# A change to a kernel

A Trainium2 kernel in raw Bass for eight cores. Each change is traced through the code before it is run; then its result is given, and at the end why.

## The inputs

From the reference program:

~~~python
kernel_name = 'mk_prb_d1_jaxref_1024_9a9a9c'
def setup_inputs(seed: int = 0):
    np.random.seed(seed)
    _w = jnp.asarray
    def _L0_attn_setup():
        import jax, jax.numpy as jnp
        import numpy as np
        DIM = 1024
        NUM_HEADS = 16
        HEAD_DIM = DIM // NUM_HEADS
        SCALE = HEAD_DIM ** (-0.5)
        WINDOW = 256
        EXT = WINDOW // 2
        B, N = (4, 4096)
        def _local_attention(x, w_qkv, b_qkv, w_proj, b_proj):
            b, n, c = x.shape
            h, hd, w, e = (NUM_HEADS, HEAD_DIM, WINDOW, EXT)
            g = n // w
            kw_len = w + 2 * e
            qkv = (x @ w_qkv.T + b_qkv).reshape(b, n, 3, h, hd).transpose(2, 0, 3, 1, 4)
            q, k, v = (qkv[0], qkv[1], qkv[2])
            qw = q.reshape(b, h, g, w, hd)
            kp = jnp.pad(k, ((0, 0), (0, 0), (e, e), (0, 0)))
            vp = jnp.pad(v, ((0, 0), (0, 0), (e, e), (0, 0)))
            idx = jnp.arange(g)[:, None] * w + jnp.arange(kw_len)[None, :]
            kw = kp[:, :, idx]
            vw = vp[:, :, idx]
            dots = jnp.einsum('bhgqd,bhgkd->bhgqk', qw, kw) * SCALE
            pos = idx - e
            valid = (pos >= 0) & (pos < n)
            dots = jnp.where(valid[None, None, :, None, :], dots, -jnp.inf)
            attn = jax.nn.softmax(dots, axis=-1)
            out = jnp.einsum('bhgqk,bhgkd->bhgqd', attn, vw)
            out = out.reshape(b, h, n, hd).transpose(0, 2, 1, 3).reshape(b, n, c)
            return out @ w_proj.T + b_proj
        key = jax.random.key(seed)
        ks = jax.random.split(key, 5)
        x = jax.random.normal(ks[0], (B, N, DIM), dtype=jnp.float32)
        w_qkv = jax.random.normal(ks[1], (3 * DIM, DIM), dtype=jnp.float32) * 0.02
        b_qkv = jnp.zeros((3 * DIM,), dtype=jnp.float32)
        w_proj = jax.random.normal(ks[2], (DIM, DIM), dtype=jnp.float32) * 0.02
        b_proj = jnp.zeros((DIM,), dtype=jnp.float32)
        return {'x': x, 'w_qkv': w_qkv, 'b_qkv': b_qkv, 'w_proj': w_proj, 'b_proj': b_proj}
    _L0_attn_in = _L0_attn_setup()
    def _L0_ffn_setup():
        import jax, jax.numpy as jnp
        import numpy as np
        E, TOP_K, D, H = (8, 2, 1024, 2048)
        B, S = (2, 2048)
        key = jax.random.key(seed)
        ks = jax.random.split(key, 10)
        s = 0.02
        return {'x': jax.random.normal(ks[0], (B, S, D), dtype=jnp.float32), 'gate_w': jax.random.normal(ks[1], (E, D), dtype=jnp.float32) * s, 'gate_b': jnp.zeros((E,), dtype=jnp.float32), 'w0': jax.random.normal(ks[2], (E, H, D), dtype=jnp.float32) * s, 'b0': jnp.zeros((E, H), dtype=jnp.float32), 'w1': jax.random.normal(ks[3], (E, H, D), dtype=jnp.float32) * s, 'b1': jnp.zeros((E, H), dtype=jnp.float32), 'w2': jax.random.normal(ks[4], (E, D, H), dtype=jnp.float32) * s, 'b2': jnp.zeros((E, D), dtype=jnp.float32)}
    _L0_ffn_in = _L0_ffn_setup()
    _d = {
        "L0_attn_x": _L0_attn_in["x"],
        "L0_attn_w_qkv": _L0_attn_in["w_qkv"],
        "L0_attn_b_qkv": _L0_attn_in["b_qkv"],
        "L0_attn_w_proj": _L0_attn_in["w_proj"],
        "L0_attn_b_proj": _L0_attn_in["b_proj"],
        "L0_ffn_gate_w": _L0_ffn_in["gate_w"],
        "L0_ffn_gate_b": _L0_ffn_in["gate_b"],
        "L0_ffn_w0": _L0_ffn_in["w0"],
        "L0_ffn_b0": _L0_ffn_in["b0"],
        "L0_ffn_w1": _L0_ffn_in["w1"],
        "L0_ffn_b1": _L0_ffn_in["b1"],
        "L0_ffn_w2": _L0_ffn_in["w2"],
        "L0_ffn_b2": _L0_ffn_in["b2"],
    }
    _x0 = _d["L0_attn_x"]
    _d["L0_attn_x"] = jax.random.normal(jax.random.fold_in(jax.random.key(seed), 1), (8, 2048, 1024), dtype=_x0.dtype)
    del _x0
    return _d
~~~

## The kernel

This version passes the check below. Parts that the changes do not touch are left out, as marked.

~~~python
import numpy as np
from contextlib import ExitStack
import concourse.bass as bass
import concourse.mybir as mybir
from concourse.bass_utils import run_bass_kernel_spmd
F32 = mybir.dt.float32
BF16 = mybir.dt.bfloat16
I32 = mybir.dt.int32
U8 = mybir.dt.uint8
AF = mybir.ActivationFunctionType
ALU = mybir.AluOpType
AX = mybir.AxisListType.X
D = 1024
T = 2048
NT = 16
NP = 8
NW = 8
NE = 8
HF = 2048
NB = 39
NB1 = NB + 1
FAR = 4096
EXP_SHIFT = -10.0
KB = 1024
NCF = 128 + 128 + 64 + 16 + 8 + 8 + 1
def klist(w):
    return [kt for kt in range(2 * w - 1, 2 * w + 3) if 0 <= kt < NT]
def halves(w):
    kl = klist(w)
    return [kl[0:2], kl[2:]]
def build_order():
    o = [("LS", 0), ("LN", 0), ("LS", 1), ("LN", 1)]
    for t in range(8):
        o.append(("XT", t))
        if t + 2 < 8:
            o += [("LS", t + 2), ("LN", t + 2)]
        o.append(("V", t, 0))
    o.append(("GS",))
    for t in range(8):
# ... lines 40 to 42 left out
    fill = {u: [] for u in range(64)}
# ... lines 44 to 46 left out
            fill[p].append(("LT", p - 1))
    for i in range(4):
        fill[2 * i + 1] += [("QK", 1, i, 0), ("QK", 1, i, 1)]
        fill[i] += [("LS", 8 + i), ("LN", 8 + i)]
        fill[1 + i] += [("XT", 8 + i)]
        fill[5 + i] += [("LS", 12 + i)]
    for i in range(4):
        fill[8 + i] += [("QK", 1, 4 + i, 0), ("QK", 1, 4 + i, 1)]
    fill[8] = [("LT", 7)] + fill[8] + [("RT1",), ("V", 8, 0)]
# ... lines 56 to 62 left out
    for p in range(8):
        fill[16 + p] += [("QK", 2, p, 0), ("QK", 2, p, 1)]
        fill[32 + p] += [("QK", 3, p, 0), ("QK", 3, p, 1)]
    fill[16] += [("RT3",)]
    for i in range(4):
        fill[18 + i] += [("LN", 12 + i)]
        fill[19 + i] += [("XT", 12 + i)]
# ... lines 70 to 93 left out
ORDER = build_order()
GUSE = {}
GEV = []
# ... lines 97 to 101 left out
GCNT = [sum(1 for x in GEV[:i + 1] if x == GEV[i]) for i in range(len(GEV))]
def build_program():
    nc = bass.Bass("TRN2", target_bir_lowering=False)
    x_in = nc.dram_tensor("x", [T, D], F32, kind="ExternalInput")
    xTc_in = nc.dram_tensor("xTc", [8 * 128, 2048], F32, kind="ExternalInput")
    wv_in = nc.dram_tensor("wv", [2 * 128, 4096], F32, kind="ExternalInput")
    wqk_in = nc.dram_tensor("wqk", [8 * 128, 2048], F32, kind="ExternalInput")
    wp_in = nc.dram_tensor("wp", [128, 8192], F32, kind="ExternalInput")
    wa_in = [nc.dram_tensor(f"wa{n}", [NE * 128, 8192], F32, kind="ExternalInput") for n in range(4)]
    wb_in = [nc.dram_tensor(f"wb{n}", [NE * 128, 4096], F32, kind="ExternalInput") for n in range(4)]
    b2p_in = nc.dram_tensor("b2p", [9, D], F32, kind="ExternalInput")
    bv_in = nc.dram_tensor("bv", [D], F32, kind="ExternalInput")
    bt_in = nc.dram_tensor("bt", [128, 1024], F32, kind="ExternalInput")
    cf_in = nc.dram_tensor("cf", [128, NCF], F32, kind="ExternalInput")
    out_hbm = nc.dram_tensor("out", [T + 128, D], F32, kind="ExternalOutput")
    xn_hbm = nc.dram_tensor("xn_scratch", [T, D], BF16)
    stack = ExitStack()
    USABLE = 206 * KB
    arena = nc.alloc_sbuf_tensor("arena", [128, USABLE], U8)
    base = nc.lookup_mloc(arena).addr
    def sb(name, shape, dtype, off):
        return nc.alloc_sbuf_tensor_at(name, shape, dtype, offset=base + off)
    OTH = 152 * KB
    pos = [OTH]
    def perm(name, shape, dtype):
        n = int(np.prod(shape[1:])) * (2 if dtype == BF16 else 4)
        t = sb(name, shape, dtype, pos[0])
        pos[0] += (n + 31) // 32 * 32
        return t
# ... lines 131 to 138 left out
    id_bf = perm("id_bf", [128, 128], BF16)
# ... lines 140 to 149 left out
    CBO = pos[0]
    cb = [sb(f"cb{i}", [128, 128], F32, CBO + i * 512) for i in range(2)]
    F = sb("F", [128, 32 * 5], F32, CBO)
# ... lines 153 to 156 left out
    wv = [sb(f"wv{h}", [128, 8 * 512], BF16, 32 * KB + h * 8 * KB) for h in range(2)]
    xnT = [sb(f"xnT{i}", [128, 8 * 512], BF16, 48 * KB + i * 8 * KB) for i in range(2)]
    XSO = [64 * KB, 68 * KB, 144 * KB, 148 * KB]
    xs = [sb(f"xs{i}", [128, D], F32, XSO[i]) for i in range(4)]
    qr = [sb(f"qr{i}", [128, NP * 512], BF16, 72 * KB + i * 8 * KB) for i in range(2)]
    kr = [sb(f"kr{i}", [128, NP * 512], BF16, 88 * KB + i * 8 * KB) for i in range(2)]
    vr = [sb(f"vr{i}", [128, D], BF16, 104 * KB + i * 2 * KB) for i in range(12)]
    xTc = [sb(f"xTc{i}", [128, 8 * 256], F32, 128 * KB + i * 8 * KB) for i in range(2)]
    wp = sb("wp", [128, 8 * D], BF16, 128 * KB)
    xnr = [sb(f"xnr{i}", [128, D], BF16, OTH + 6 * KB + i * 2 * KB) for i in range(2)]
    bvb = sb("bvb", [128, D], F32, OTH + 10 * KB)
    ABO = OTH + 14 * KB
    lgT = [sb(f"lgT{i}", [8, 256], F32, ABO + 3072 + i * KB) for i in range(2)]
    RT = [sb(f"rt{i}", [128, 128], F32, ABO + i * 512) for i in range(10)]
# ... lines 171 to 174 left out
    ohb = sb("ohb", [128, 8 * 195], BF16, ABO + 2 * KB)
    exps = [sb(f"exp{i}", [128, 1024], BF16, OTH + 19 * KB + 512 + i * 2 * KB) for i in range(4)]
    ob = [sb(f"ob{i}", [128, D], F32, OTH + 27 * KB + 512 + i * 4 * KB) for i in range(2)]
    gwT = sb("gwT9", [9, T], BF16, OTH + 35 * KB + 512)
    b2p = sb("b2p", [9, D], BF16, OTH + 39 * KB + 512)
    rc = [sb(f"rc{i}", [128, 256], F32, OTH + 41 * KB + 512 + i * KB) for i in range(2)]
    aot = [sb(f"aot{i}", [128, NP * 256], BF16, OTH + 43 * KB + 512 + i * 4 * KB) for i in range(2)]
    SMO = OTH + 51 * KB + 512
    smp = [SMO]
    def small(name, shape, dtype):
        n = int(np.prod(shape[1:])) * (2 if dtype == BF16 else 4)
        t = sb(name, shape, dtype, smp[0])
        smp[0] += (n + 31) // 32 * 32
        return t
    st6 = small("st6", [128, 12], F32)
    mv = small("mv", [128, 2 * NT], F32)
    rs = small("rs", [128, NT], F32)
    nb_ = small("nb", [128, NT], F32)
    nw = small("nw", [128, 2], F32)
    g_sb = small("g_sb", [128, 8], F32)
    t16 = [small(f"t16{i}", [128, 16], F32) for i in range(5)]
    ones_f = small("ones_f", [128, 128], F32)
    e8 = [small(f"e8{i}", [128, 8], F32) for i in range(5)]
    t32 = [small(f"t32{i}", [128, 32], F32) for i in range(2)]
    thr = small("thr", [128, 16], F32)
    lraw = small("lraw", [128, 128], F32)
    tls = sb("tls", [128, 195], F32, OTH + 51 * KB + 512 + 1344)
    assert smp[0] <= OTH + 54 * KB, smp[0] - OTH
    D0A, D1A = base, base + 72 * KB
    wex = sb("wex", [128, 64 * KB], BF16, 0)
# ... lines 205 to 221 left out
    ps01 = nc.alloc_psum_tensor("ps01", [128, 1024], F32)
    ps23 = nc.alloc_psum_tensor("ps23", [128, 1024], F32)
    psav = [nc.alloc_psum_tensor(f"psav{i}", [128, 512], F32) for i in range(2)]
    psg = [nc.alloc_psum_tensor(f"psg{i}", [128, 512], F32) for i in range(2)]
# ... lines 226 to 228 left out
    def sem(name):
        return stack.enter_context(nc.semaphore(name))
    d_cf = sem("d_cf")
    d_bvb = sem("d_bvb")
    d_x = [sem(f"d_x{i}") for i in range(4)]
    d_xn = [sem(f"d_xn{i}") for i in range(2)]
    d_xT = [sem(f"d_xT{i}") for i in range(2)]
    d_xres = [sem(f"d_xres{i}") for i in range(2)]
    d_o = [sem(f"d_o{i}") for i in range(2)]
    d_bt = sem("d_bt")
    d_wv = [sem(f"d_wv{i}") for i in range(2)]
    d_qk = [sem(f"d_qk{i}") for i in range(NP)]
# ... lines 241 to 248 left out
    s_av = sem("s_av")
# ... lines 250 to 255 left out
    s_st = sem("s_st")
    s_gd = sem("s_gd")
# ... lines 258 to 272 left out
    NH = 4 * NB
    def ghead(t, it):
        i = GUSE[it]
        if i >= 2:
            t.wait_ge(s_gd if GEV[i - 2] == "D" else s_ga, GCNT[i - 2])
        return psg[i % 2]
    def gbank(it):
        return psg[GUSE[it] % 2]
    def nhalf(u, h):
        return 2 * u + h
    def xnslice(t, k):
        c = t // 4
        o = k * 512 + (t % 4) * 128
        return xnT[c % 2][:, o:o + 128]
    def pe_program(t):
        for it in ORDER:
            n = it[0]
            if n == "XT":
# ... lines 291 to 294 left out
                t.wait_ge(s_ln, ti + 1)
                for k in range(8):
                    m = t.transpose(ps[:].bitcast(BF16)[:, k * 128:(k + 1) * 128],
                                    xnr[ti % 2][:, k * 128:(k + 1) * 128], id_bf[:])
                m.then_inc(s_g, 1)
            elif n == "V":
                ti, h = it[1:]
# ... lines 302 to 435 left out
        def dyn(off):
            r = tr[nr[0] % 4]
            nr[0] += 1
            t.reg_add(r, rp, off)
            v = bass.RuntimeValue.of_register_unchecked(r, min_val=base, max_val=base + 128 * KB - 1024,
                                                        guaranteed_mod_val=0, out_of_modulus=2)
            return a8[:, bass.ds(v - base, 1024)].bitcast(BF16)
# ... lines 443 to 458 left out
        def t_step(s):
            t.wait_ge(s_act, s + 1)
            if s >= 1:
                t.wait_ge(s_at, s)
            for j in range(4):
                m = t.transpose(psg[0][:].bitcast(BF16)[:, j * 128:(j + 1) * 128],
                                act[s % 2][:, j * 128:(j + 1) * 128], id_bf[:])
            m.then_inc(s_t, 1)
        def h_step(s, which):
            b, nn = divmod(s, 4)
            dst = (ph1 if which == 0 else ph0)[s % 2]
            for k in range(8):
                o = which * 8192 + k * 1024
                if nn == 0:
                    rhs = sa0[:, o // 2:o // 2 + 512]
                else:
                    rhs = dyn(16 * KB * (nn - 1) + o)
                m = t.matmul(dst, xTb[b % 2][:, k * 128:(k + 1) * 128], rhs, start=k == 0, stop=k == 7)
            return m
# ... lines 478 to 513 left out
    def dve_program(v):
# ... lines 515 to 523 left out
        def te(ap):
            return ap.rearrange("p (t e) -> p t e", e=8)
        def be(ap, n=NT):
            return ap[:, :, None].broadcast_to([128, n, 8])
        def bt_(ap):
            return ap[:, None, :].broadcast_to([128, NT, 8])
        def col(ap):
            return ap[:, :, None]
        M1, M2, L, A0, A1, A2 = (RT[i][:] for i in range(6))
        W = RT[8][:]
        MB = RT[9][:].bitcast(BF16)[:, 0:128]
        m1, m2, w1, w2, ee = (x[:] for x in t16)
        nblk, C, C2, st8, n8 = (x[:] for x in e8)
        for it in ORDER:
            n = it[0]
            if n == "LS":
                ti = it[1]
                v.wait_ge(d_x[ti % 4], 16 * (ti // 4 + 1))
                for h in range(2):
                    v.bn_stats(st6[:, h * 6:(h + 1) * 6], xs[ti % 4][:, h * 512:(h + 1) * 512])
                v.drain()
                mcol = mv[:, 2 * ti:2 * ti + 1]
                vcol = mv[:, 2 * ti + 1:2 * ti + 2]
                rcol = rs[:, ti:ti + 1]
                v.bn_aggr(mv[:, 2 * ti:2 * ti + 2], st6[:].rearrange("p (a b) -> p a b", b=6))
                v.drain()
                v.tensor_scalar(out=vcol, in0=vcol, scalar1=1e-5, scalar2=None, op0=ALU.add)
                v.drain()
                v.tensor_scalar(out=nw[:, 0:1].bitcast(I32), in0=vcol.bitcast(I32), scalar1=-0.5,
                                scalar2=float(0x5F3759DF), op0=ALU.mult, op1=ALU.add)
                v.drain()
                for step in range(3):
                    to = rcol if step == 2 else nw[:, 0:1]
                    v.tensor_tensor(nw[:, 1:2], nw[:, 0:1], nw[:, 0:1], ALU.mult)
                    v.drain()
                    v.scalar_tensor_tensor(out=nw[:, 1:2], in0=nw[:, 1:2], scalar=-0.5, in1=vcol, op0=ALU.mult,
                                           op1=ALU.mult)
                    v.drain()
                    v.scalar_tensor_tensor(out=to, in0=nw[:, 1:2], scalar=1.5, in1=nw[:, 0:1], op0=ALU.add,
                                           op1=ALU.mult)
                    v.drain()
                v.scalar_tensor_tensor(out=nb_[:, ti:ti + 1], in0=mcol, scalar=-1.0, in1=rcol, op0=ALU.mult,
                                       op1=ALU.mult).then_inc(s_st, 1)
            elif n == "V":
                ti, h = it[1:]
                v.wait_ge(s_g, GUSE[it] + 1)
# ... lines 570 to 573 left out
            elif n == "GS":
                v.wait_ge(s_g, GUSE[it] + 1)
                v.tensor_copy(g_sb[:], gbank(it)[:, 0:8]).then_inc(s_gd, 1)
            elif n == "QK" and it[3] == 0:
                c, p, _w = it[1:]
                v.wait_ge(s_g, GUSE[it] + 1)
                v.tensor_scalar(out=qr[c % 2][:, p * 512:(p + 1) * 512], in0=gbank(it)[:], scalar1=bqk[:, p:p + 1],
                                scalar2=None, op0=ALU.add).then_inc(s_gd, 1)
            elif n == "LG":
                v.wait_ge(s_g, GUSE[it] + 1)
                v.tensor_copy(lgT[it[1] % 2][:], gbank(it)[0:8, 0:256]).then_inc(s_gd, 1)
            elif n == "LT":
                j = it[1]
# ... lines 587 to 628 left out
            elif n == "RK":
                v.wait_ge(s_g, GUSE[it] + 1)
                v.tensor_copy(RT[6][:], gbank(it)[:, 0:128])
                v.tensor_copy(RT[7][:], gbank(it)[:, 128:256]).then_inc(s_gd, 1)
            elif n == "GW":
                j = it[1]
                v.wait_ge(s_g, GUSE[it] + 1)
                v.tensor_copy(gwT[0:8, j * 512:(j + 1) * 512], gbank(it)[0:8, :]).then_inc(s_gd, 1)
            elif n == "RT3":
                v.drain()
                a, bq = RT[7][:], L
                for sft, o in ((8, L), (16, A0), (32, A1), (64, A2)):
# ... lines 641 to 645 left out
                v.tensor_tensor(L, A2, RT[7][:], ALU.subtract)
                v.drain()
                v.tensor_tensor(A0, L, RT[6][:], ALU.add)
                c816 = RT[4][:].rearrange("p (e j) -> p e j", j=16)
                v.tensor_tensor(c816, n8[:, :, None].broadcast_to([128, 8, 16]),
                                thr[:, None, :].broadcast_to([128, 8, 16]), ALU.is_gt)
                v.drain()
# ... lines 653 to 661 left out
                    a = o
                v.tensor_tensor(st8, C, nblk, ALU.subtract)
                v.drain()
                for k, M in ((0, M1), (1, M2)):
                    v.tensor_tensor(A1, M, A0, ALU.mult)
                    v.tensor_tensor(te(A2), te(M), bt_(st8), ALU.mult)
                    v.drain()
                    v.tensor_reduce(col(lo[:, k * 16:(k + 1) * 16]), te(A1), AX, ALU.add)
                    v.tensor_reduce(col(bid[:, k * 16:(k + 1) * 16]), te(A2), AX, ALU.add)
                    v.drain()
                c3 = cmp3[:].rearrange("p (a j) -> p a j", j=15)
                v.tensor_tensor(c3, lo[:, :, None].broadcast_to([128, 32, 15]),
                                thr[:, None, 1:16].broadcast_to([128, 32, 15]), ALU.is_ge)
                v.drain()
# ... lines 676 to 691 left out
                    v.drain()
                    v.tensor_tensor(F3[:, :, f + 1], F3[:, :, f], tb, ALU.subtract)
                v.drain()
                c7 = [x[:].rearrange("p (b e) -> p b e", e=7) for x in blk7]
                E, odd, stE, lc, last, an, base_, even, tmp = (x[:] for x in btmp)
                ib = iota[:, 0:NB1]
                v.tensor_tensor(c7[0], ib[:, :, None].broadcast_to([128, NB1, 7]),
# ... lines 699 to 715 left out
                v.drain()
                v.scalar_tensor_tensor(out=idx_s[:], in0=last[:, 0:NB], scalar=-float(FAR), in1=base_[:, 0:NB],
                                       op0=ALU.mult, op1=ALU.add)
                for i in range(3):
                    v.tensor_scalar(out=an, in0=lc, scalar1=float(i), scalar2=None, op0=ALU.is_equal)
                    if i:
                        v.scalar_tensor_tensor(out=tmp, in0=lc, scalar=float(i), in1=last, op0=ALU.is_lt, op1=ALU.mult)
# ... lines 723 to 772 left out
                v.drain().then_inc(s_tab, 1)
            elif n == "PROJ":
                ti, h = it[1:]
                v.wait_ge(d_xres[ti % 2], 16 * (ti // 2 + 1))
                v.wait_ge(s_g, GUSE[it] + 1)
                hs = slice(h * 512, (h + 1) * 512)
                v.tensor_tensor(ob[ti % 2][:, hs], ob[ti % 2][:, hs], gbank(it)[:], ALU.add).then_inc(s_gd, 1)
            elif n == "AV":
                u = it[1]
                w, p = divmod(u, 8)
# ... lines 783 to 791 left out
        def bias_block(b):
            v.reg_load(rb, bta_t[0:1, b:b + 1])
            val = bass.RuntimeValue.of_register_unchecked(rb, min_val=btA, max_val=btA + 7 * 512,
                                                          guaranteed_mod_val=0, out_of_modulus=4)
            v.tensor_copy(cb[b % 2][:], b8[:, bass.ds(val - btA, 512)].bitcast(F32))
        def bias_rows(s):
            b, nn = divmod(s, 4)
            for j in range(2):
                for q in range(4):
                    lane = 16 * j + 4 * nn + q
                    v.stream_shuffle(brow[s % 2][j][:, q * 128:(q + 1) * 128], cb[b % 2][:], [lane] * 32)
# ... lines 803 to 825 left out
    def act_program(s):
        for it in ORDER:
            n = it[0]
            if n == "LN":
                ti = it[1]
                s.wait_ge(s_st, ti + 1)
                if ti >= 2:
                    s.wait_ge(s_g, GUSE[("XT", ti - 2)] + 1)
                    s.wait_ge(d_xn[ti % 2], 16 * (ti // 2))
                s.activation(out=xnr[ti % 2][:], in_=xs[ti % 4][:], func=AF.Identity, bias=nb_[:, ti:ti + 1],
                             scale=rs[:, ti:ti + 1]).then_inc(s_ln, 1)
            elif n == "XT":
                ti = it[1]
# ... lines 839 to 842 left out
                s.activation(out=xnT[c % 2][:].rearrange("p (k x) -> p k x", x=512)[:, :, (ti % 4) * 128:(ti % 4 + 1) * 128],
                             in_=gbank(it)[:].bitcast(BF16).rearrange("p (k x) -> p k x", x=128),
                             func=AF.Copy).then_inc(s_ga, 1)
            elif n == "QK" and it[3] == 1:
                c, p, _w = it[1:]
                s.wait_ge(s_g, GUSE[it] + 1)
                s.activation(out=kr[c % 2][:, p * 512:(p + 1) * 512], in_=gbank(it)[:], func=AF.Identity,
                             bias=bqk[:, 8 + p:9 + p], scale=1.0).then_inc(s_ga, 1)
            elif n == "S":
                u, h = it[1:]
# ... lines 853 to 867 left out
        def at_step(q):
            s.wait_ge(s_t, q + 1)
            if q >= 3:
                s.wait_ge(s_y, q - 2)
            s.activation(out=acT[q % 3][:], in_=psg[0][:].bitcast(BF16)[:, 0:512],
                         func=AF.Copy).then_inc(s_at, 1)
        def ye_step(b):
            s.wait_ge(s_y, 4 * b + 4)
            if b >= 3:
                s.wait_ge(d_sc, 16 * (b - 2))
            for h in range(2):
                m = s.activation(out=yb[b % 3][:, h * 512:(h + 1) * 512], in_=psav[h][:], func=AF.Copy,
                                 scale=gate[:, b:b + 1])
            m.then_inc(s_ye, 1)
        s.wait_ge(s_tab, 1)
        s.wait_ge(s_gd, sum(1 for x in GEV if x == "D"))
        s.wait_ge(d_o[0], 16 * 8)
        s.wait_ge(d_o[1], 16 * 8)
        for q in range(NH):
            b, nn = divmod(q, 4)
            s.wait_ge(s_t1, q + 1)
# ... lines 889 to 902 left out
    def sp_program(q):
        def load_x(ti):
            q.dma_start(out=xs[ti % 4][:], in_=x_in[ti * 128:(ti + 1) * 128, :]).then_inc(d_x[ti % 4], 16)
        def load_xT(j):
            q.dma_start(out=xTc[j % 2][:], in_=xTc_in[j * 128:(j + 1) * 128, :]).then_inc(d_xT[j % 2], 16)
        def load_res(ti):
            q.dma_start(out=ob[ti % 2][:], in_=x_in[ti * 128:(ti + 1) * 128, :]).then_inc(d_xres[ti % 2], 16)
        load_x(0)
        q.dma_start(out=cf[:], in_=cf_in[:]).then_inc(d_cf, 16)
        for ti in range(1, 4):
            load_x(ti)
        q.dma_start(out=bvb[:], in_=bv_in[None, :].partition_broadcast(128)).then_inc(d_bvb, 16)
        for it in ORDER:
            n = it[0]
            if n == "LN":
                ti = it[1]
                q.wait_ge(s_ln, ti + 1)
                q.dma_start(out=xn_hbm[ti * 128:(ti + 1) * 128, :], in_=xnr[ti % 2][:]).then_inc(d_xn[ti % 2], 16)
                if ti < 4 or 8 <= ti < 12:
                    load_x(ti + 4)
            elif n == "V" and it[1:] == (0, 1):
                q.wait_ge(s_g, GUSE[it] + 1)
# ... lines 925 to 935 left out
            elif n == "PROJ" and it[2] == 1:
                ti = it[1]
                q.wait_ge(s_gd, GCNT[GUSE[it]])
                q.dma_start(out=out_hbm[ti * 128:(ti + 1) * 128, :], in_=ob[ti % 2][:]).then_inc(d_o[ti % 2], 16)
                if ti + 2 < NT:
                    q.wait_ge(d_o[ti % 2], 16 * (ti // 2 + 1))
                    load_res(ti + 2)
            elif n == "TAB":
                q.wait_ge(s_g, GUSE[("XT", 15)] + 1)
                q.wait_ge(d_xn[0], 16 * 8)
                q.wait_ge(d_xn[1], 16 * 8)
                q.dma_start(out=bt[:], in_=bt_in[:]).then_inc(d_bt, 16)
    def pool_program(g):
        for h in range(2):
            g.dma_start(out=wv[h][:], in_=wv_in[h * 128:(h + 1) * 128, :]).then_inc(d_wv[h], 16)
        for p in range(NP):
            g.dma_start(out=wqk[p][:], in_=wqk_in[p * 128:(p + 1) * 128, :]).then_inc(d_qk[p], 16)
        g.dma_start(out=b2p[:], in_=b2p_in[:]).then_inc(d_b2p, 16)
# ... lines 954 to 958 left out
        def rows(out, table, idx, b, sm):
            g.indirect_dma_start(out=out, out_offset=None, in_=table[:],
                                 in_offset=bass.IndirectOffsetOnAxis(ap=idx[:, b:b + 1], axis=0),
                                 bounds_check=last_w, oob_is_err=False).then_inc(sm, 16)
        def gather(b):
            g.indirect_dma_start(out=xr[b % 3][:], out_offset=None, in_=xn_hbm[:],
                                 in_offset=bass.IndirectOffsetOnAxis(ap=tok_g[:, b:b + 1], axis=0),
                                 bounds_check=last_t, oob_is_err=False).then_inc(d_xr[b % 3], 16)
        def scatter(b):
            g.wait_ge(s_ye, b + 1)
            if b:
                g.wait_ge(d_sc, 16 * b)
            g.indirect_dma_start(out=out_hbm[:], out_offset=bass.IndirectOffsetOnAxis(ap=tok_s[:, b:b + 1], axis=0),
                                 in_=yb[b % 3][:], in_offset=None, bounds_check=last_o, oob_is_err=True,
                                 compute_op=ALU.add).then_inc(d_sc, 16)
        g.wait_ge(s_tab, 1)
        g.wait_ge(d_xn[0], 16 * 8)
        g.wait_ge(d_xn[1], 16 * 8)
        g.wait_ge(s_g, max(GUSE[("QK", 3, 7, 1)], GUSE[("V", 15, 1)]) + 1)
        g.wait_ge(s_gd, GCNT[GUSE[("V", 15, 1)]])
        for b in range(3):
            gather(b)
# ... lines 981 to 986 left out
        for n in (1, 2, 3):
            g.dma_start(out=sbn[n][:], in_=wb_in[n][0:128, :]).then_inc(d_b[n], 16)
        g.wait_ge(s_ao, 64)
        for b in range(NB):
            if b:
                g.wait_ge(s_y, 4 * b - 1)
                rows(sbn[2][:], wb_in[2], idx_s, b - 1, d_b[2])
# ... lines 994 to 1001 left out
                for q in range(2):
                    rows(wad[q][0], wa_in[1], idx_d[2][q], b, d_a[1])
            if b:
                if b == 1:
                    g.wait_ge(d_o[0], 16 * 8)
                    g.wait_ge(d_o[1], 16 * 8)
                scatter(b - 1)
            if b + 1 < NB:
                g.wait_ge(s_h0, 4 * b + 3)
# ... lines 1011 to 1026 left out
                rows(sbn[1][:], wb_in[1], idx_s, b, d_b[1])
        scatter(NB - 1)
        g.wait_ge(d_sc, 16 * NB)
        g.wait_ge(d_o[0], 16 * 8)
        g.wait_ge(d_o[1], 16 * 8)
    with nc.Block() as block:
        @block.tensor
        def _(t):
            pe_program(t)
        @block.vector
        def _(v):
            dve_program(v)
        @block.scalar
        def _(s):
            act_program(s)
        @block.sync
        def _(q):
            sp_program(q)
        @block.gpsimd
        def _(g):
            pool_program(g)
    stack.close()
    return nc
def host_layout(L0_attn_w_qkv, L0_attn_b_qkv, L0_attn_w_proj, L0_attn_b_proj, L0_ffn_gate_w, L0_ffn_gate_b,
# ... lines 1051 to 1055 left out
    wv = c(wvT.transpose(2, 1, 0, 3).reshape(256, 4096))
# ... lines 1057 to 1066 left out
    bt = c(np.tile(lanes.transpose(1, 0, 2).reshape(32, 1024), (4, 1)))
# ... lines 1068 to 1080 left out
def core_layout(x):
    return {
        "x": np.ascontiguousarray(x),
        "xTc": np.ascontiguousarray(x.T.reshape(8, 128, 8, 256).transpose(2, 1, 0, 3).reshape(1024, 2048)),
    }
def kernel(L0_attn_x, L0_attn_w_qkv, L0_attn_b_qkv, L0_attn_w_proj, L0_attn_b_proj,
           L0_ffn_gate_w, L0_ffn_gate_b, L0_ffn_w0, L0_ffn_b0, L0_ffn_w1, L0_ffn_b1,
           L0_ffn_w2, L0_ffn_b2):
    x = np.asarray(L0_attn_x, dtype=np.float32)
    shared = host_layout(L0_attn_w_qkv, L0_attn_b_qkv, L0_attn_w_proj, L0_attn_b_proj, L0_ffn_gate_w,
                         L0_ffn_gate_b, L0_ffn_w0, L0_ffn_b0, L0_ffn_w1, L0_ffn_b1, L0_ffn_w2, L0_ffn_b2)
    in_maps = [dict(shared, **core_layout(x[c])) for c in range(8)]
    nc = build_program()
    res = run_bass_kernel_spmd(nc, in_maps, core_ids=list(range(8)))
    out = np.stack([np.asarray(res.results[c]["out"])[:T] for c in range(8)], axis=0)
    return np.ascontiguousarray(out.astype(np.float32))
~~~

## The check

Each version is built for the chip and then run in the instruction-level simulator with its race detector on. The run must end, and the outputs must be finite and agree with the reference within bounds. A version can fail by a data race, a semaphore race, a deadlock, NaN or inf, wrong values, a read of memory that it has not written, or a refusal by the build. The simulator fills memory that was never written with NaN and refuses most reads of bytes that still belong to an earlier tile.

## Change 1, to the kernel above

~~~diff
--- before.py
+++ after.py
@@ -29,11 +29,13 @@
     kl = klist(w)
     return [kl[0:2], kl[2:]]
 def build_order():
-    o = [("LS", 0), ("LN", 0), ("LS", 1), ("LN", 1)]
+    o = [("LS", 0), ("LS", 1), ("NW", 0, 2), ("LN", 0), ("LN", 1), ("LS", 2), ("LS", 3), ("NW", 2, 2)]
     for t in range(8):
+        if t == 2:
+            o += [("LS", i) for i in range(4, 8)] + [("NW", 4, 4)]
         o.append(("XT", t))
         if t + 2 < 8:
-            o += [("LS", t + 2), ("LN", t + 2)]
+            o.append(("LN", t + 2))
         o.append(("V", t, 0))
     o.append(("GS",))
     for t in range(8):
@@ -47,9 +49,10 @@
             fill[p].append(("LT", p - 1))
     for i in range(4):
         fill[2 * i + 1] += [("QK", 1, i, 0), ("QK", 1, i, 1)]
-        fill[i] += [("LS", 8 + i), ("LN", 8 + i)]
-        fill[1 + i] += [("XT", 8 + i)]
-        fill[5 + i] += [("LS", 12 + i)]
+        fill[i // 2] += [("LS", 8 + i)] + ([("NW", 8, 4)] if i == 3 else [])
+        fill[2 + i] += [("LN", 8 + i)]
+        fill[3 + i] += [("XT", 8 + i)]
+        fill[5 + i // 2] += [("LS", 12 + i)] + ([("NW", 12, 4)] if i == 3 else [])
     for i in range(4):
         fill[8 + i] += [("QK", 1, 4 + i, 0), ("QK", 1, 4 + i, 1)]
     fill[8] = [("LT", 7)] + fill[8] + [("RT1",), ("V", 8, 0)]
@@ -63,7 +66,8 @@
     for p in range(8):
         fill[16 + p] += [("QK", 2, p, 0), ("QK", 2, p, 1)]
         fill[32 + p] += [("QK", 3, p, 0), ("QK", 3, p, 1)]
-    fill[16] += [("RT3",)]
+    for i in range(6):
+        fill[16 + i] += [("RT3", i)]
     for i in range(4):
         fill[18 + i] += [("LN", 12 + i)]
         fill[19 + i] += [("XT", 12 + i)]
@@ -163,7 +167,8 @@
     vr = [sb(f"vr{i}", [128, D], BF16, 104 * KB + i * 2 * KB) for i in range(12)]
     xTc = [sb(f"xTc{i}", [128, 8 * 256], F32, 128 * KB + i * 8 * KB) for i in range(2)]
     wp = sb("wp", [128, 8 * D], BF16, 128 * KB)
-    xnr = [sb(f"xnr{i}", [128, D], BF16, OTH + 6 * KB + i * 2 * KB) for i in range(2)]
+    xnr = [sb(f"xnr{i}", [128, D], BF16, (80 if i < 4 else 92) * KB + i * 2 * KB) for i in range(8)]
+    xnr += [sb(f"xnr{8 + i}", [128, D], BF16, OTH + 6 * KB + i * 2 * KB) for i in range(2)]
     bvb = sb("bvb", [128, D], F32, OTH + 10 * KB)
     ABO = OTH + 14 * KB
     lgT = [sb(f"lgT{i}", [8, 256], F32, ABO + 3072 + i * KB) for i in range(2)]
@@ -175,6 +180,7 @@
     ohb = sb("ohb", [128, 8 * 195], BF16, ABO + 2 * KB)
     exps = [sb(f"exp{i}", [128, 1024], BF16, OTH + 19 * KB + 512 + i * 2 * KB) for i in range(4)]
     ob = [sb(f"ob{i}", [128, D], F32, OTH + 27 * KB + 512 + i * 4 * KB) for i in range(2)]
+    ob += [sb(f"ob{2 + i}", [128, D], F32, (112 + 4 * i) * KB) for i in range(2)]
     gwT = sb("gwT9", [9, T], BF16, OTH + 35 * KB + 512)
     b2p = sb("b2p", [9, D], BF16, OTH + 39 * KB + 512)
     rc = [sb(f"rc{i}", [128, 256], F32, OTH + 41 * KB + 512 + i * KB) for i in range(2)]
@@ -190,7 +196,7 @@
     mv = small("mv", [128, 2 * NT], F32)
     rs = small("rs", [128, NT], F32)
     nb_ = small("nb", [128, NT], F32)
-    nw = small("nw", [128, 2], F32)
+    nw = small("nw", [128, 12], F32)
     g_sb = small("g_sb", [128, 8], F32)
     t16 = [small(f"t16{i}", [128, 16], F32) for i in range(5)]
     ones_f = small("ones_f", [128, 128], F32)
@@ -198,7 +204,7 @@
     t32 = [small(f"t32{i}", [128, 32], F32) for i in range(2)]
     thr = small("thr", [128, 16], F32)
     lraw = small("lraw", [128, 128], F32)
-    tls = sb("tls", [128, 195], F32, OTH + 51 * KB + 512 + 1344)
+    tls = sb("tls", [128, 195], F32, OTH + 51 * KB + 512 + 1376)
     assert smp[0] <= OTH + 54 * KB, smp[0] - OTH
     D0A, D1A = base, base + 72 * KB
     wex = sb("wex", [128, 64 * KB], BF16, 0)
@@ -231,10 +237,11 @@
     d_cf = sem("d_cf")
     d_bvb = sem("d_bvb")
     d_x = [sem(f"d_x{i}") for i in range(4)]
+    d_xne = sem("d_xne")
     d_xn = [sem(f"d_xn{i}") for i in range(2)]
     d_xT = [sem(f"d_xT{i}") for i in range(2)]
-    d_xres = [sem(f"d_xres{i}") for i in range(2)]
-    d_o = [sem(f"d_o{i}") for i in range(2)]
+    d_xres = [sem(f"d_xres{i}") for i in range(4)]
+    d_o = [sem(f"d_o{i}") for i in range(4)]
     d_bt = sem("d_bt")
     d_wv = [sem(f"d_wv{i}") for i in range(2)]
     d_qk = [sem(f"d_qk{i}") for i in range(NP)]
@@ -280,6 +287,12 @@
         return psg[GUSE[it] % 2]
     def nhalf(u, h):
         return 2 * u + h
+    def oslot(t):
+        return t % 2 if t < 10 else (t - 8) % 4
+    def ocount(t):
+        return sum(1 for i in range(t + 1) if oslot(i) == oslot(t))
+    def xnrow(t):
+        return xnr[t if t < 8 else 8 + t % 2]
     def xnslice(t, k):
         c = t // 4
         o = k * 512 + (t % 4) * 128
@@ -295,7 +308,7 @@
                 t.wait_ge(s_ln, ti + 1)
                 for k in range(8):
                     m = t.transpose(ps[:].bitcast(BF16)[:, k * 128:(k + 1) * 128],
-                                    xnr[ti % 2][:, k * 128:(k + 1) * 128], id_bf[:])
+                                    xnrow(ti)[:, k * 128:(k + 1) * 128], id_bf[:])
                 m.then_inc(s_g, 1)
             elif n == "V":
                 ti, h = it[1:]
@@ -542,28 +555,29 @@
                 for h in range(2):
                     v.bn_stats(st6[:, h * 6:(h + 1) * 6], xs[ti % 4][:, h * 512:(h + 1) * 512])
                 v.drain()
-                mcol = mv[:, 2 * ti:2 * ti + 1]
-                vcol = mv[:, 2 * ti + 1:2 * ti + 2]
-                rcol = rs[:, ti:ti + 1]
                 v.bn_aggr(mv[:, 2 * ti:2 * ti + 2], st6[:].rearrange("p (a b) -> p a b", b=6))
                 v.drain()
-                v.tensor_scalar(out=vcol, in0=vcol, scalar1=1e-5, scalar2=None, op0=ALU.add)
-                v.drain()
-                v.tensor_scalar(out=nw[:, 0:1].bitcast(I32), in0=vcol.bitcast(I32), scalar1=-0.5,
+            elif n == "NW":
+                t0_, k = it[1:]
+                mcol = mv[:, 2 * t0_:2 * (t0_ + k):2]
+                vcol = mv[:, 2 * t0_ + 1:2 * (t0_ + k):2]
+                rcol = rs[:, t0_:t0_ + k]
+                ya, yb_, vv = nw[:, 0:k], nw[:, 4:4 + k], nw[:, 8:8 + k]
+                v.tensor_scalar(out=vv, in0=vcol, scalar1=1e-5, scalar2=None, op0=ALU.add)
+                v.drain()
+                v.tensor_scalar(out=ya.bitcast(I32), in0=vv.bitcast(I32), scalar1=-0.5,
                                 scalar2=float(0x5F3759DF), op0=ALU.mult, op1=ALU.add)
                 v.drain()
                 for step in range(3):
-                    to = rcol if step == 2 else nw[:, 0:1]
-                    v.tensor_tensor(nw[:, 1:2], nw[:, 0:1], nw[:, 0:1], ALU.mult)
-                    v.drain()
-                    v.scalar_tensor_tensor(out=nw[:, 1:2], in0=nw[:, 1:2], scalar=-0.5, in1=vcol, op0=ALU.mult,
-                                           op1=ALU.mult)
-                    v.drain()
-                    v.scalar_tensor_tensor(out=to, in0=nw[:, 1:2], scalar=1.5, in1=nw[:, 0:1], op0=ALU.add,
-                                           op1=ALU.mult)
-                    v.drain()
-                v.scalar_tensor_tensor(out=nb_[:, ti:ti + 1], in0=mcol, scalar=-1.0, in1=rcol, op0=ALU.mult,
-                                       op1=ALU.mult).then_inc(s_st, 1)
+                    to = rcol if step == 2 else ya
+                    v.tensor_tensor(yb_, ya, ya, ALU.mult)
+                    v.drain()
+                    v.scalar_tensor_tensor(out=yb_, in0=yb_, scalar=-0.5, in1=vv, op0=ALU.mult, op1=ALU.mult)
+                    v.drain()
+                    v.scalar_tensor_tensor(out=to, in0=yb_, scalar=1.5, in1=ya, op0=ALU.add, op1=ALU.mult)
+                    v.drain()
+                v.scalar_tensor_tensor(out=nb_[:, t0_:t0_ + k], in0=mcol, scalar=-1.0, in1=rcol, op0=ALU.mult,
+                                       op1=ALU.mult).then_inc(s_st, k)
             elif n == "V":
                 ti, h = it[1:]
                 v.wait_ge(s_g, GUSE[it] + 1)
@@ -576,6 +590,8 @@
                 v.tensor_copy(g_sb[:], gbank(it)[:, 0:8]).then_inc(s_gd, 1)
             elif n == "QK" and it[3] == 0:
                 c, p, _w = it[1:]
+                if c == 1 and p == 0:
+                    v.wait_ge(d_xne, 16 * 8)
                 v.wait_ge(s_g, GUSE[it] + 1)
                 v.tensor_scalar(out=qr[c % 2][:, p * 512:(p + 1) * 512], in0=gbank(it)[:], scalar1=bqk[:, p:p + 1],
                                 scalar2=None, op0=ALU.add).then_inc(s_gd, 1)
@@ -634,7 +650,7 @@
                 j = it[1]
                 v.wait_ge(s_g, GUSE[it] + 1)
                 v.tensor_copy(gwT[0:8, j * 512:(j + 1) * 512], gbank(it)[0:8, :]).then_inc(s_gd, 1)
-            elif n == "RT3":
+            elif n == "RT3" and it[1] == 0:
                 v.drain()
                 a, bq = RT[7][:], L
                 for sft, o in ((8, L), (16, A0), (32, A1), (64, A2)):
@@ -646,6 +662,8 @@
                 v.tensor_tensor(L, A2, RT[7][:], ALU.subtract)
                 v.drain()
                 v.tensor_tensor(A0, L, RT[6][:], ALU.add)
+                v.drain()
+            elif n == "RT3" and it[1] == 1:
                 c816 = RT[4][:].rearrange("p (e j) -> p e j", j=16)
                 v.tensor_tensor(c816, n8[:, :, None].broadcast_to([128, 8, 16]),
                                 thr[:, None, :].broadcast_to([128, 8, 16]), ALU.is_gt)
@@ -662,6 +680,7 @@
                     a = o
                 v.tensor_tensor(st8, C, nblk, ALU.subtract)
                 v.drain()
+            elif n == "RT3" and it[1] == 2:
                 for k, M in ((0, M1), (1, M2)):
                     v.tensor_tensor(A1, M, A0, ALU.mult)
                     v.tensor_tensor(te(A2), te(M), bt_(st8), ALU.mult)
@@ -669,6 +688,7 @@
                     v.tensor_reduce(col(lo[:, k * 16:(k + 1) * 16]), te(A1), AX, ALU.add)
                     v.tensor_reduce(col(bid[:, k * 16:(k + 1) * 16]), te(A2), AX, ALU.add)
                     v.drain()
+            elif n == "RT3" and it[1] == 3:
                 c3 = cmp3[:].rearrange("p (a j) -> p a j", j=15)
                 v.tensor_tensor(c3, lo[:, :, None].broadcast_to([128, 32, 15]),
                                 thr[:, None, 1:16].broadcast_to([128, 32, 15]), ALU.is_ge)
@@ -692,6 +712,7 @@
                     v.drain()
                     v.tensor_tensor(F3[:, :, f + 1], F3[:, :, f], tb, ALU.subtract)
                 v.drain()
+            elif n == "RT3" and it[1] == 4:
                 c7 = [x[:].rearrange("p (b e) -> p b e", e=7) for x in blk7]
                 E, odd, stE, lc, last, an, base_, even, tmp = (x[:] for x in btmp)
                 ib = iota[:, 0:NB1]
@@ -716,6 +737,7 @@
                 v.drain()
                 v.scalar_tensor_tensor(out=idx_s[:], in0=last[:, 0:NB], scalar=-float(FAR), in1=base_[:, 0:NB],
                                        op0=ALU.mult, op1=ALU.add)
+            elif n == "RT3" and it[1] == 5:
                 for i in range(3):
                     v.tensor_scalar(out=an, in0=lc, scalar1=float(i), scalar2=None, op0=ALU.is_equal)
                     if i:
@@ -773,10 +795,11 @@
                 v.drain().then_inc(s_tab, 1)
             elif n == "PROJ":
                 ti, h = it[1:]
-                v.wait_ge(d_xres[ti % 2], 16 * (ti // 2 + 1))
+                v.wait_ge(d_xres[oslot(ti)], 16 * ocount(ti))
+                obt = ob[oslot(ti)]
                 v.wait_ge(s_g, GUSE[it] + 1)
                 hs = slice(h * 512, (h + 1) * 512)
-                v.tensor_tensor(ob[ti % 2][:, hs], ob[ti % 2][:, hs], gbank(it)[:], ALU.add).then_inc(s_gd, 1)
+                v.tensor_tensor(obt[:, hs], obt[:, hs], gbank(it)[:], ALU.add).then_inc(s_gd, 1)
             elif n == "AV":
                 u = it[1]
                 w, p = divmod(u, 8)
@@ -828,11 +851,11 @@
             n = it[0]
             if n == "LN":
                 ti = it[1]
-                s.wait_ge(s_st, ti + 1)
-                if ti >= 2:
+                s.wait_ge(s_st, 2 if ti < 2 else 4 if ti < 4 else ti // 4 * 4 + 4)
+                if ti >= 10:
                     s.wait_ge(s_g, GUSE[("XT", ti - 2)] + 1)
-                    s.wait_ge(d_xn[ti % 2], 16 * (ti // 2))
-                s.activation(out=xnr[ti % 2][:], in_=xs[ti % 4][:], func=AF.Identity, bias=nb_[:, ti:ti + 1],
+                    s.wait_ge(d_xn[ti % 2], 16 * ((ti - 8) // 2))
+                s.activation(out=xnrow(ti)[:], in_=xs[ti % 4][:], func=AF.Identity, bias=nb_[:, ti:ti + 1],
                              scale=rs[:, ti:ti + 1]).then_inc(s_ln, 1)
             elif n == "XT":
                 ti = it[1]
@@ -845,6 +868,8 @@
                              func=AF.Copy).then_inc(s_ga, 1)
             elif n == "QK" and it[3] == 1:
                 c, p, _w = it[1:]
+                if c == 1 and p == 0:
+                    s.wait_ge(d_xne, 16 * 8)
                 s.wait_ge(s_g, GUSE[it] + 1)
                 s.activation(out=kr[c % 2][:, p * 512:(p + 1) * 512], in_=gbank(it)[:], func=AF.Identity,
                              bias=bqk[:, 8 + p:9 + p], scale=1.0).then_inc(s_ga, 1)
@@ -881,8 +906,8 @@
             m.then_inc(s_ye, 1)
         s.wait_ge(s_tab, 1)
         s.wait_ge(s_gd, sum(1 for x in GEV if x == "D"))
-        s.wait_ge(d_o[0], 16 * 8)
-        s.wait_ge(d_o[1], 16 * 8)
+        for i in range(2):
+            s.wait_ge(d_o[i], 16 * 6)
         for q in range(NH):
             b, nn = divmod(q, 4)
             s.wait_ge(s_t1, q + 1)
@@ -906,7 +931,7 @@
         def load_xT(j):
             q.dma_start(out=xTc[j % 2][:], in_=xTc_in[j * 128:(j + 1) * 128, :]).then_inc(d_xT[j % 2], 16)
         def load_res(ti):
-            q.dma_start(out=ob[ti % 2][:], in_=x_in[ti * 128:(ti + 1) * 128, :]).then_inc(d_xres[ti % 2], 16)
+            q.dma_start(out=ob[oslot(ti)][:], in_=x_in[ti * 128:(ti + 1) * 128, :]).then_inc(d_xres[oslot(ti)], 16)
         load_x(0)
         q.dma_start(out=cf[:], in_=cf_in[:]).then_inc(d_cf, 16)
         for ti in range(1, 4):
@@ -917,8 +942,11 @@
             if n == "LN":
                 ti = it[1]
                 q.wait_ge(s_ln, ti + 1)
-                q.dma_start(out=xn_hbm[ti * 128:(ti + 1) * 128, :], in_=xnr[ti % 2][:]).then_inc(d_xn[ti % 2], 16)
-                if ti < 4 or 8 <= ti < 12:
+                if ti < 4:
+                    load_x(ti + 4)
+                q.dma_start(out=xn_hbm[ti * 128:(ti + 1) * 128, :],
+                            in_=xnrow(ti)[:]).then_inc(d_xne if ti < 8 else d_xn[ti % 2], 16)
+                if 8 <= ti < 12:
                     load_x(ti + 4)
             elif n == "V" and it[1:] == (0, 1):
                 q.wait_ge(s_g, GUSE[it] + 1)
@@ -936,18 +964,27 @@
             elif n == "PROJ" and it[2] == 1:
                 ti = it[1]
                 q.wait_ge(s_gd, GCNT[GUSE[it]])
-                q.dma_start(out=out_hbm[ti * 128:(ti + 1) * 128, :], in_=ob[ti % 2][:]).then_inc(d_o[ti % 2], 16)
-                if ti + 2 < NT:
-                    q.wait_ge(d_o[ti % 2], 16 * (ti // 2 + 1))
-                    load_res(ti + 2)
+                q.dma_start(out=out_hbm[ti * 128:(ti + 1) * 128, :],
+                            in_=ob[oslot(ti)][:]).then_inc(d_o[oslot(ti)], 16)
+                if ti == 6:
+                    q.wait_ge(s_av, 40)
+                    load_res(10)
+                    load_res(11)
+                nxt = [i for i in range(ti + 1, NT) if oslot(i) == oslot(ti)]
+                if nxt:
+                    q.wait_ge(d_o[oslot(ti)], 16 * ocount(ti))
+                    load_res(nxt[0])
             elif n == "TAB":
                 q.wait_ge(s_g, GUSE[("XT", 15)] + 1)
-                q.wait_ge(d_xn[0], 16 * 8)
-                q.wait_ge(d_xn[1], 16 * 8)
+                q.wait_ge(d_xn[0], 16 * 4)
+                q.wait_ge(d_xn[1], 16 * 4)
                 q.dma_start(out=bt[:], in_=bt_in[:]).then_inc(d_bt, 16)
     def pool_program(g):
-        for h in range(2):
-            g.dma_start(out=wv[h][:], in_=wv_in[h * 128:(h + 1) * 128, :]).then_inc(d_wv[h], 16)
+        g.wait_ge(d_x[1], 16)
+        g.dma_start(out=wv[0][:], in_=wv_in[0:128, :]).then_inc(d_wv[0], 16)
+        g.wait_ge(d_x[3], 16)
+        g.dma_start(out=wv[1][:], in_=wv_in[128:256, :]).then_inc(d_wv[1], 16)
+        g.wait_ge(d_x[3], 32)
         for p in range(NP):
             g.dma_start(out=wqk[p][:], in_=wqk_in[p * 128:(p + 1) * 128, :]).then_inc(d_qk[p], 16)
         g.dma_start(out=b2p[:], in_=b2p_in[:]).then_inc(d_b2p, 16)
@@ -972,8 +1009,9 @@
                                  in_=yb[b % 3][:], in_offset=None, bounds_check=last_o, oob_is_err=True,
                                  compute_op=ALU.add).then_inc(d_sc, 16)
         g.wait_ge(s_tab, 1)
-        g.wait_ge(d_xn[0], 16 * 8)
-        g.wait_ge(d_xn[1], 16 * 8)
+        g.wait_ge(d_xne, 16 * 8)
+        g.wait_ge(d_xn[0], 16 * 4)
+        g.wait_ge(d_xn[1], 16 * 4)
         g.wait_ge(s_g, max(GUSE[("QK", 3, 7, 1)], GUSE[("V", 15, 1)]) + 1)
         g.wait_ge(s_gd, GCNT[GUSE[("V", 15, 1)]])
         for b in range(3):
@@ -987,6 +1025,8 @@
         for n in (1, 2, 3):
             g.dma_start(out=sbn[n][:], in_=wb_in[n][0:128, :]).then_inc(d_b[n], 16)
         g.wait_ge(s_ao, 64)
+        for i in range(4):
+            g.wait_ge(d_o[i], 16 * (6 if i < 2 else 2))
         for b in range(NB):
             if b:
                 g.wait_ge(s_y, 4 * b - 1)
@@ -1002,9 +1042,6 @@
                 for q in range(2):
                     rows(wad[q][0], wa_in[1], idx_d[2][q], b, d_a[1])
             if b:
-                if b == 1:
-                    g.wait_ge(d_o[0], 16 * 8)
-                    g.wait_ge(d_o[1], 16 * 8)
                 scatter(b - 1)
             if b + 1 < NB:
                 g.wait_ge(s_h0, 4 * b + 3)
@@ -1027,8 +1064,6 @@
                 rows(sbn[1][:], wb_in[1], idx_s, b, d_b[1])
         scatter(NB - 1)
         g.wait_ge(d_sc, 16 * NB)
-        g.wait_ge(d_o[0], 16 * 8)
-        g.wait_ge(d_o[1], 16 * 8)
     with nc.Block() as block:
         @block.tensor
         def _(t):
~~~

### Trace

1. Hunks in order.
- `build_order`: `LS` split from a new batched `NW`; `LN`, `XT` and `LS` positions for tiles 8 to 15 move; `RT3` splits into six parts.
- `xnr`: eight early slots at computed offsets plus two in the old place. `ob`: two more slots at 112 and 116 KB.
- `nw` grows to 12 columns; `tls` moves by 32 bytes.
- New `d_xne`; `d_xres` and `d_o` become four each.
- Helpers `oslot`, `ocount`, `xnrow`; `XT` transposes read `xnrow`.
- DVE: batched Newton, `s_st` rises by k; `QK 1` waits on `d_xne`; `RT3` parts; `PROJ` slot.
- ACT: `LN` waits on batch totals; `QK 1` waits on `d_xne`; final `d_o` waits change.
- SP: `load_x` before the xn store, `load_res` by slot, `TAB` counts.
- Pool: weight loads wait on `d_x`; gather waits add `d_xne`; `d_o` waits move earlier.

2. Newton batches. `LS` 0 and 1, then `NW 0 2` raises `s_st` to 2; `NW 2 2` to 4; `NW 4 4` to 8; later batches to 12 and 16. `LN` waits for 2 at tiles 0 and 1, 4 at tiles 2 and 3, 8 at tiles 4 to 7, 12 at 8 to 11, 16 at 12 to 15. Columns: `mv[:, 2*t0_:2*(t0_+k):2]` gives k means and the odd start gives k variances. `nw[:, 0:k]`, `nw[:, 4:4+k]` and `nw[:, 8:8+k]` do not overlap for k up to 4. Between dependent operations stands `v.drain()`, the last one before `nb_` included.

3. Could the early order lock up? `LS 4` needs `d_x[0]` at 32, from `load_x(4)`, issued after `LN 0`. `LS 7` needs `load_x(7)`, issued after `LN 3`, which stands in the t = 1 pass, before the `LS 4` to `LS 7` group. `LN 3` needs `s_st` 4, already given. Pool's first load needs only `load_x(1)`, and the `wqk` loads need `load_x(7)`. No cycle in the printed lines. `xs[0]` is refilled only after `s_ln` shows `LN 0` done, and `LS 0` precedes that through `s_st`.

4. `small` and `tls`. `nw` had 8 bytes, padded to 32; now 48, padded to 64. Everything after it moves 32 bytes. `tls` moves from 1344 to 1376. Sum up to the last `e8`: 64 + 128 + 64 + 64 + 64 + 32 + 320 + 512 + 128 = 1376, so `tls` still starts on `e8[4]`, the same overlay as before.

5. Offsets of `xnr`. The line is `(80 if i < 4 else 92) * KB + i * 2 * KB`.
- i = 0..3: 80, 82, 84, 86 KB, so 80 to 88 KB: exactly `qr[1]` (72 + 8 = 80 KB, 8 KB long).
- i = 4: 92 + 8 = 100 KB; i = 5: 102; i = 6: 104; i = 7: 106, ending at 108 KB.
- `kr[1]` is at 88 + 8 = 96 KB to 104 KB. So `xnr[4]` and `xnr[5]` lie in `kr[1]`, but `xnr[6]` is 104 to 106 KB and `xnr[7]` is 106 to 108 KB.
- `vr[i]` is at `104 * KB + i * 2 * KB`: `vr[0]` is 104 to 106 and `vr[1]` 106 to 108 KB.
So `xnr[6]` is `vr[0]` and `xnr[7]` is `vr[1]`, byte for byte.

6. Are `vr[0]` and `vr[1]` live then? The DVE's `V` body (lines 570 to 573) is left out, so the slot index is not printed. `vr` has 12 slots for 16 tiles. The new `ob[2]`, `ob[3]` at 112 to 120 KB cover `vr[4]` to `vr[7]`, and `load_res(10)` waits `s_av` 40, five windows; `klist(4)` is tiles 7 to 10, the last window to use tile 7. That fits slot = tile mod 12, so tiles 0 and 1 sit in `vr[0]` and `vr[1]`. Window 0 uses tiles 0, 1 and 2, so those rows must hold until attention starts.

7. Order of the accesses. The DVE meets `V 0 0` and `V 1 0` (t = 0 and 1) and then, at t = 2, `LS 4..7` and `NW 4 4`. `LN 6` on ACT waits `s_st` 8, hence comes after both evacuations and writes all 1024 columns of `xnr[6]`. The first half of tile 0's values is overwritten by normalised tile 6; the same happens for tile 1 with `LN 7`. That alone makes window 0 wrong.

8. The second halves. SP stores `xnrow(6)` to `xn_hbm` after `s_ln` 7, incrementing `d_xne`. `V 0 1` later has the DVE write columns 512 to 1023 of `vr[0]`, the bytes that this DMA reads. Which wait orders the two? The PE's `XT 6` read is ordered before `V 0 1` through PE order and `s_g`. The DMA's completion shows only in `d_xne`. Its printed waits are at `QK` with `c == 1 and p == 0` (DVE and ACT) and before Pool's gathers. `QK 1 0` first appears in `fill[1]`, in the unit phase. The position of `V 0 1` is in left-out lines of `build_order`; the `for t in range(8)` loop after `GS` is the natural place, ahead of the units. The diff adds no `d_xne` wait to `V`. So a DMA read and a DVE write of `vr[0]`, and of `vr[1]` for tile 7, are unordered. An issued DMA proves nothing about its read: the Trainium skill's DMA page gives the completion semaphore as the ordering.

9. Does `d_x` give the order indirectly? `load_x(7)` completes independently of the store of tile 6, and SP issuing later DMAs does not show completion. That does not close it.

10. Remaining places. `oslot`: slot 0 holds 0, 2, 4, 6, 8, 12, six uses; slots 2 and 3 hold two each; waits of 6 and 2 match. After `PROJ 8` the next in slot 0 is 12, loaded after `d_o[0]` reaches 80, which is `ocount(8)` = 5. `LN 10` waits `d_xn[0]` at 16, the store of tile 8. `TAB` waits 64 on each, four stores each. `d_xne` is shared by eight stores, but every wait asks for the full 128.

11. `RT3` parts run in DVE order with parts ending on drains, except part 4: its last write is `idx_s`, while part 5 starts by writing `an` from `lc`, which was settled before. `A0` is covered by the new drain.

12. Weighing. The slot arithmetic puts `xnr[6]` and `xnr[7]` on `vr[0]` and `vr[1]`. The unordered store read against the DVE write of `V 0 1` comes during the run, before outputs are compared; a race detector should stop there. If the left-out order put `V 0 1` after the `d_xne` wait, the overwritten values of step 7 would remain. The forecast is a data race, with the overwritten values of step 7 second.

Verdict before the run: it fails with a data race (chance of passing: 4 in 100).

### Result

The version failed with a data race.

~~~text
RaceCondition: Single-core race (core 0)
WRITE(vr0_85) without proper synchronization with prior op READ(xnr6_106) that updates d_xne to 112, but this WRITE only waited on d_xne >= 48. The prior op is SDMA packets on HWDGE queue of SP (qSPDynamicHW) engines 0,1,2,3,4,5,6,7,8,9,10,11,12,13,14,15 (#16 on engine 0).
Prior Instruction I-17760 :  SP DMACopy out=[dt.bfloat16@xn_scratch_set+786432:[[1024, 128], [1, 1024]]] in=[dt.bfloat16@xnr6_106_set:[[1024, 128], [1, 1024]]] queue=qSPDynamicHW mode=Copy oob_is_err=True cce_op=AluOpType.bypass single_packet=False ant_dge_precooked=True  update:S[d_xne]+=16
Current Instruction I-12250 : DVE TensorTensor out=[dt.bfloat16@vr0_85_set+512:[[1024, 128], [1, 512]]] in=[dt.float32@psg1_set:[[512, 128], [1, 512]], dt.float32@bvb_110_set+512:[[1024, 128], [1, 512]]] op=AluOpType.add  update:S[s_gd]++1
~~~

## Trying a fix

Steps 5 and 8 found this: `xnr[6]` lies on `vr[0]`; its store is the seventh (`d_xne` 112), while the DVE write of `vr0` at column 512 waited for only 48. Base 88 puts slots 4 to 7 at 96 to 104 KB, exactly `kr[1]`, behind ACT's wait for 128.

~~~diff
--- before.py
+++ after.py
@@ -168,5 +168,5 @@
     xTc = [sb(f"xTc{i}", [128, 8 * 256], F32, 128 * KB + i * 8 * KB) for i in range(2)]
     wp = sb("wp", [128, 8 * D], BF16, 128 * KB)
-    xnr = [sb(f"xnr{i}", [128, D], BF16, (80 if i < 4 else 92) * KB + i * 2 * KB) for i in range(8)]
+    xnr = [sb(f"xnr{i}", [128, D], BF16, (80 if i < 4 else 88) * KB + i * 2 * KB) for i in range(8)]
     xnr += [sb(f"xnr{8 + i}", [128, D], BF16, OTH + 6 * KB + i * 2 * KB) for i in range(2)]
     bvb = sb("bvb", [128, D], F32, OTH + 10 * KB)
~~~

Slots 4 to 7 become 96, 98, 100 and 102 KB, so no early slot touches `vr`. `kr[1]` is first written at `QK 1 0 1`, after ACT has waited for all eight stores, and the PE's transposes precede that item's `s_g`. No count or total changes. What remains is a fault in the moved `RT3` parts, the `ob` slots over `vr`, or an overlay in left-out lines; the printed counts agree, so a pass is likely. Chance of passing: 88 in 100.

The patched version passed the check.

The run confirms that with base 88 the race is gone and that no other fault shows in the simulator; the patched version was not run on a chip. The patch cures the fault and gives up nothing: all eight early slots, the batched Newton steps and the split `RT3` stay, and no wait is added. The other parts of the change passed only together, so none is proven alone.

## Why change 1 failed

A staging slot laid over another buffer is safe only where the slot's writes come while the buffer holds nothing still needed, and the buffer's next writer is ordered after the slot's last reader, for example by its own wait or through another engine's. The change puts that wait in `QK` for `c == 1 and p == 0`, which covers `qr[1]` and `kr[1]` but not `vr`. Before it, `xnr` had two slots at `OTH + 6 * KB`, and `LN` waited on `d_xn` before reuse.

A chip would be harmed: nothing that the DVE waited for shows that the store of tile 6 has been read, and `LN 6` also overwrites live values (not run).

The trace in hindsight. The forecast was right, and by the real cause: step 5 found the overlap and step 8 the unordered pair.

Step 1 is too wide in one place: of tiles 8 to 15, `LN` and `XT` move only for 8 to 11, since the lines with `("LN", 12 + i)` and `("XT", 12 + i)` are unchanged in the diff. Nothing later rests on it. Step 8's search for `d_xne` waits alone is too narrow for a DMA's read: within one ring a later packet's write comes after an earlier packet's read, so the completion of a later DMA can also show that a read is over. The 48 in the message fits that: `LS 7` waits for `load_x(7)`, which SP issues after the stores of tiles 0 to 2 and before that of tile 6. As step 9 says, this does not cover tile 6. Recounted, steps 4, 5 and 10 hold.

Steps 6 and 8 rested on left-out lines: the slot of `V`, and the place of `V 0 1`. The message settles both for tile 0. Tile 7 on `vr[1]` and the wrong values of step 7 were not shown by a run. The patched version has neither overlap.

To carry over. When staging buffers are laid over later buffers by a computed offset with two bases, evaluate every index to its last byte and name the buffer there, then check that the buffer holds nothing live while the slot is in use, and that its next writer is ordered, directly or through other waits, after the slot's last reader.
